# A change to a kernel

A Trainium2 kernel in raw Bass. Each change is traced through the code before it is run; then its result is given, and at the end why.

## The inputs

The reference program's inputs, by name, type and shape:

~~~text
L0_attn_u: float32 [4, 1024, 256]
L0_attn_in_w: float32 [256, 768]
L0_attn_in_b: float32 [768]
L0_attn_short_w: float32 [768, 3]
L0_attn_short_b: float32 [768]
L0_attn_mlp_w1: float32 [3, 64]
L0_attn_mlp_b1: float32 [64]
L0_attn_mlp_w2: float32 [64, 64]
L0_attn_mlp_b2: float32 [64]
L0_attn_mlp_w3: float32 [64, 64]
L0_attn_mlp_b3: float32 [64]
L0_attn_mlp_wo: float32 [64, 256]
L0_attn_freq: float32 [1, 64]
L0_attn_filt_bias: float32 [256]
L0_attn_out_w: float32 [256, 256]
L0_attn_out_b: float32 [256]
L0_ffn_w1: float32 [1024, 256]
L0_ffn_b1: float32 [1024]
L0_ffn_w2: float32 [256, 1024]
L0_ffn_b2: float32 [256]
L0_c: float32 [4, 256]
L0_wmod: float32 [256, 1536]
L1_attn_Wq: float32 [256, 1024]
L1_attn_Wk: float32 [256, 256]
L1_attn_Wv: float32 [256, 256]
L1_attn_Wo: float32 [1024, 256]
L1_ffn_Wr: float32 [256, 8]
L1_ffn_br: float32 [8]
L1_ffn_W1: float32 [8, 256, 256]
L1_ffn_b1: float32 [8, 256]
L1_ffn_W2: float32 [8, 256, 256]
L1_ffn_b2: float32 [8, 256]
L1_c: float32 [4, 256]
L1_wmod: float32 [256, 1536]
~~~

## The kernel

This version passes the check below. Parts that the changes do not touch are left out, as marked.

~~~python
from contextlib import ExitStack
import numpy as np
import concourse.bass as bass
from concourse import mybir
F32 = mybir.dt.float32
F32R = mybir.dt.float32r
U32 = mybir.dt.uint32
ALU = mybir.AluOpType
ACT = mybir.ActivationFunctionType
AX = mybir.AxisListType.X
P = 128
B, L, D = 4, 1024, 256
NT = L // P
ND = D // P
HALF = 512
NHALF = L // HALF
EPS = 1e-5
S = 256
NB = L // S
ST = S // P
# ... lines 21 to 27 left out
HEADS, KV, HD = 16, 4, 64
GQ = HEADS // KV
QCOL, KCOL, VCOL = 0, HEADS * HD, (HEADS + KV) * HD
QKV = (HEADS + 2 * KV) * HD
TURNS = 4 + 2 * (KV - 1)
# ... lines 33 to 40 stand in the diff
POOL_PAIRS = ((1, 1), (1, 2), (1, 3), (2, 2))
DVE_PAIRS = tuple(p for p in PAIRS if p not in POOL_PAIRS)
# ... lines 43 to 48 left out
def shape_constants():
# ... lines 50 to 57 left out
    tr = np.linspace(0.0, L - 1.0, L, dtype=np.float32)[:, None]
# ... lines 59 to 64 left out
    freqs = np.arange(L, dtype=np.float32)[:, None] * inv_freq[None, :]
    emb = np.concatenate([freqs, freqs], axis=-1)
    cos, sin = np.cos(emb)[:, 0::2], np.sin(emb)[:, 0::2]
# ... lines 68 to 74 stand in the diff
            return stack.enter_context(nc.sbuf_tensor(name, shape, dt))
        def sem(name):
            return es.enter_context(nc.semaphore(name))
        x = sb("x", [P, NT, D])
        ident = sb("ident", [P, P])
        wqkv = sb("wqkv", [P, 2, ND, QKV], F32R)
        wo = sb("wo", [P, HEADS * HD // P, D])
# ... lines 82 to 93 left out
        rows = sb("rows", [P, 2, D])
        alpha2 = sb("alpha2", [P, D])
# ... lines 96 to 104 stand in the diff
        var = sb("var", [P, NT])
        rstd = sb("rstd", [P, NT])
        hT = sb("hT", [P, 2, ND, L], F32R)
        hrow = sb("hrow", [P, NT, D])
        work = sb("work", [P, 4, HALF])
# ... lines 110 to 113 left out
        with ExitStack() as a:
# ... lines 115 to 148 left out
            with ExitStack() as a2:
                gfull = sb("gfull", [P, 4, HALF], F32, a2)
                gT = sb("gT", [P, 2, NH1, L], F32R, a2)
        with ExitStack() as a:
# ... lines 153 to 168 stand in the diff
                                             + NB * 2 * ST * D)
# ... lines 170 to 179 left out
        def turned(k):
            n = k if k < 4 else 2 + k % 2
# ... lines 182 to 195 stand in the diff
            h, g = (k // 2, 0) if k < 4 else (k % 2, k // 2 - 1)
            return q_scratch[g % 2, :, :, h * HALF:(h + 1) * HALF]
        ps = es.enter_context(nc.psum_tensor("ps", [P, 8, HALF], F32))
# ... lines 199 to 202 left out
        names = ["loaded", "loaded_filter", "loaded_c", "loaded_windows", "const_made", "filter_angle",
# ... lines 204 to 206 left out
                 "vrow_done", "prod_done", "y_dve", "y_pool", "yv_done", "gelu_done", "g_lo_done", "h_lo_done",
# ... lines 208 to 216 stand in the diff
            s[n] = sem(n)
        ready = [sem(f"ready{i}") for i in range(8)]
        freed = [sem(f"freed{i}") for i in range(8)]
        cleared = list(s.values()) + ready + freed
# ... lines 221 to 231 stand in the diff
            return (s["rope_done_dve"], k // 2 + 1) if k in (1, 3) else (s["rope_done"], k // 2 + 1 if k < 4 else k - 1)
        class Banks:
# ... lines 234 to 245 stand in the diff
                for q in range(b, b + n):
                    if self.owner[q] is not None:
                        pe.wait_ge(*self.owner[q])
                self.uses[b] += 1
                if until is None:
                    self.frees[b] += 1
                    until = (freed[b], self.frees[b])
                for q in range(b, b + n):
                    self.owner[q] = until
                self.chunk[key] = (b, self.uses[b])
                return b
            def wait(self, eng, key):
                b, use = self.chunk[key]
                eng.wait_ge(ready[b], use)
                return b
# ... lines 261 to 269 left out
        def _(pe):
            mm, tr = nc.tensor.matmul, nc.tensor.transpose
# ... lines 272 to 352 left out
            def project(k, col):
                for e in range(2):
                    b = bk.take(pe, ("rope", k, e), until=(s["rope_a"], 2 * k + e + 1))
                    h, c = k % 2 if k >= 4 else k // 2, col + e * P
                    split_mm(ps[:, b, :], lambda a, q: wqkv[:, a, q, c:c + P],
                             lambda a, q: hT[:, a, q, h * HALF:(h + 1) * HALF], ND).then_inc(ready[b], 1)
# ... lines 359 to 366 left out
            def score_rows(u, i):
                g, r, n = u // GQ, u % QRING, (i + 1) * P
                b = bk.take(pe, ("rows", u, i), 1 if n <= HALF else 2)
                if u == 0 and i % 4 == 0:
                    pe.wait_ge(s[f"first_rows{i // 4}"], 16 * 4)
                elif u and i == 0:
                    if u == 1:
                        pe.wait_ge(s["next_loaded"], 16 * 3)
                    pe.wait_ge(*q_loaded(u))
                    if u % GQ == 0:
                        pe.wait_ge(*k_loaded(g))
                for c in range(0, n, HALF):
                    e = min(n, c + HALF)
                    q = mm(ps[:, b + c // HALF, 0:e - c], qhh[:, r, i * P:(i + 1) * P], khl[:, g % 2, c:e],
                           start=True, stop=True)
                q.then_inc(ready[b], 1)
            def turn_maxima(u):
                b = bk.take(pe, ("nm", u), until=(s["nmr_done"], u + 1))
                pe.wait_ge(s["nm_done"], u + 1)
                tr(ps[0:NT, b, 0:P], nm[:, u % 2, :], ident[:, :]).then_inc(ready[b], 1)
# ... lines 387 to 419 stand in the diff
                    b = bk.take(pe, ("vrow", dt, h), until=(s["vrow_done"], dt * NHALF + h + 1), at=2 * dt + h)
                    for u in range(4):
                        i = tr(ps[:, b, u * P:(u + 1) * P], vx[:, dt, (4 * h + u) * P:(4 * h + u + 1) * P],
                               ident[:, :])
                    i.then_inc(ready[b], 1)
            def up_rows(n, e):
                for h in range(NHALF):
                    b = bk.take(pe, ("up", n, h), until=(s["conv_done"], n + 1), at=(2 * n + 4 * (n // 4)) % 8 + h)
                    split_mm(ps[:, b, :], lambda a, q: in_w[:, a, q, e * P:(e + 1) * P],
                             lambda a, q: hT[:, a, q, h * HALF:(h + 1) * HALF], ND).then_inc(ready[b], 1)
# ... lines 430 to 438 left out
            def inverse(ip):
                pe.wait_ge(s["y_dve"], DVE_PAIRS.index((3, 3) if ip else (0, 0)) + 1)
                pe.wait_ge(s["y_pool"], POOL_PAIRS.index((2, 2) if ip else (1, 1)) + 1)
                for dt in range(ND):
                    b = bk.take(pe, ("y", ip, dt))
                    for u in range(2):
                        blk = 2 * ip + u
# ... lines 446 to 463 left out
            with pe.Fori(0, B):
# ... lines 465 to 486 left out
                for t in range(0, NT, 2):
# ... lines 488 to 496 left out
                    i.then_inc(ready[b], 1)
# ... lines 498 to 504 left out
                project(3, QCOL)
                for i in range(NT):
                    score_rows(0, i)
                project_values(1)
# ... lines 509 to 556 stand in the diff
                normed(LN_MOE, 1)
                for k in range(TOPK):
                    pe.wait_ge(s["w1_split"], k + 1)
                    for h in range(NHALF):
                        if k == 0 and h:
                            h_ready(LN_MOE, h)
                        for n in range(ND):
                            b = bk.take(pe, ("moe1", k, h, n), until=(s["egelu_done"], (k * NHALF + h) * ND + n + 1))
                            split_mm(ps[:, b, :], lambda a, q: w1s[:, k, a, q, n * P:(n + 1) * P],
                                     lambda a, q: hT[:, a, q, h * HALF:(h + 1) * HALF], ND).then_inc(ready[b], 1)
# ... lines 567 to 578 left out
        def _(act):
            A = nc.scalar.activation
# ... lines 581 to 600 left out
            def normed(k, h, mod):
                for dt in range(ND):
                    n = (k * NHALF + h) * ND + dt
                    b = bk.wait(act, ("ln", k, h, dt))
# ... lines 605 to 613 left out
            part_ends(act, "scalar")
# ... lines 615 to 627 stand in the diff
                if u >= 2:
# ... lines 629 to 646 stand in the diff
                nc.scalar.dma_start(stored_at(k)[r:P], flat_split(k)[r:P]).then_inc(s[f"rest_stored{k // 2}"], 16)
            def load_next(h):
# ... lines 649 to 668 stand in the diff
                    A(vrow[:, 4 * h:4 * h + 4, dt * P:(dt + 1) * P],
                      ps[:, b, :].rearrange("p (t n) -> p t n", t=4), ACT.Copy).then_inc(s["vrow_done"], 1)
            with act.Fori(0, B):
                act.wait_ge(s["tap_made"], 1)
                for n, e in enumerate(E_ORDER):
# ... lines 674 to 678 left out
                    for h in range(NHALF):
                        b = bk.wait(act, ("up", n, h))
# ... lines 681 to 699 left out
                for h in range(NHALF):
                    high(2 * h)
                    high(2 * h + 1)
                    store_rest(2 * h)
                    load_next(h)
                    store_rest(2 * h + 1)
# ... lines 706 to 726 stand in the diff
                    act.wait_ge(s[f"expert_loaded{k}"], 16 * 3)
                    for h in range(NHALF):
                        for n in range(ND):
                            b = bk.wait(act, ("moe1", k, h, n))
# ... lines 731 to 736 left out
        def _(dve):
# ... lines 738 to 805 left out
            def h_low(k, h):
                for dt in range(ND):
                    n = (k * NHALF + h) * ND + dt
                    cols = slice(h * HALF, (h + 1) * HALF)
# ... lines 810 to 851 left out
            def rotate(k):
                cols = slice(0, HALF) if (k % 2 if k >= 4 else k // 2) == 0 else slice(HALF, L)
                for e in range(2):
                    b = bk.wait(dve, ("rope", k, e))
                    V.tensor_tensor(turned(k)[:, 2 * e:2 * e + 2, :], ps[:, b, :].unsqueeze(1).broadcast_to([P, 2, HALF]),
                                    rope[:, :, cols], ALU.mult).then_inc(s["rope_a"], 1)
# ... lines 858 to 863 left out
            def low(k):
                dve.wait_ge(s["rope_hi"], k + 1)
                V.tensor_tensor(split_of(k)[:, 1], turned(k)[:, 0:2, :], split_of(k)[:, 0].bitcast(F32), ALU.subtract)\
                    .then_inc(s["rope_lo"], 1)
            def row_maxima(u, i):
                n = (i + 1) * P
                b = bk.wait(dve, ("rows", u, i))
                v = (ps[:, b:b + 2, :].rearrange("p a n -> p (a n)") if n > HALF else ps[:, b, :])[:, 0:n]
                V.tensor_tensor_reduce(out=v, in0=v, in1=mrow[:, L - n:L], scale=1.0, scalar=-3e38, op0=ALU.add,
                                       op1=ALU.max, accum_out=mx[:, u % 2, i:i + 1]).then_inc(freed[b], 1)
# ... lines 874 to 889 stand in the diff
                    cols = slice(ip * HALF, (ip + 1) * HALF)
                    V.scalar_tensor_tensor(out=vx[:, dt, cols], in0=vx[:, dt, cols], scalar=filt_b[:, dt:dt + 1],
                                           in1=ps[:, b, :], op0=ALU.mult, op1=ALU.add).then_inc(freed[b], 1)
# ... lines 893 to 895 left out
            with dve.Fori(0, B) as bi:
# ... lines 897 to 899 left out
                for n, e in enumerate(E_ORDER):
                    dst = tapped(e)
                    b = bk.wait(dve, ("up", n, 1)) - 1
# ... lines 903 to 914 left out
                for n, (j, i) in enumerate(PAIRS):
# ... lines 916 to 919 left out
                    slot = 0 if pooled is None else 1 + pooled % 2
# ... lines 921 to 958 left out
                for h in range(NHALF):
                    for n in range(NH1):
# ... lines 961 to 963 left out
                        cols = slice(h * HALF, (h + 1) * HALF)
# ... lines 965 to 979 left out
                low(0)
                low(1)
                rotate(2)
                rotate(3)
# ... lines 984 to 1015 stand in the diff
                b = bk.wait(dve, ("router",))
# ... lines 1017 to 1020 left out
                V.max_index(topi[:, :], top[:, :], score[:, :]).then_inc(s["top_done"], 1)
# ... lines 1022 to 1041 left out
        def _(pool):
            G = nc.gpsimd
# ... lines 1044 to 1048 left out
            G.affine_select(out=ident[:, :], in_=ident[:, :], compare_op=ALU.not_equal, fill=1.0, base=0,
                            pattern=[[-1, P]], channel_multiplier=1)
            G.affine_select(out=mrow[:, L - P:L], in_=mrow[:, L - P:L], compare_op=ALU.is_ge, fill=MASKED, base=0,
                            pattern=[[-1, P]], channel_multiplier=1)
# ... lines 1053 to 1072 left out
            def add_bias(h, n):
                for t in range(4 * h, 4 * h + 4, 2):
                    q = G.tensor_tensor(x[:, t:t + 2, :], x[:, t:t + 2, :],
                                        terms[:, n, :].unsqueeze(1).broadcast_to([P, 2, D]), ALU.add)
                q.then_inc(s["bias_added"], 1)
            def normed_then_bias(k, h, n):
                normed(k, h)
# ... lines 1080 to 1089 stand in the diff
                G.tensor_tensor(r[:, 0, :], r[:, 0, :], r[:, 3, :], ALU.subtract)
                G.tensor_tensor(r[:, 1, :], r[:, 1, :], r[:, 2, :], ALU.add).then_inc(s["rope_done"], 1)
            with pool.Fori(0, B):
                pool.drain().then_inc(s["tap_made"], 1)
                for n, e in enumerate(E_ORDER):
                    pool.wait_ge(s["tap_done"], NHALF * n + 1)
                    v = tapped(e)[:, 0:2]
                    G.tensor_tensor(v, v, edge[:, e, :], ALU.add).then_inc(s["edge_done"], 1)
                    if n == 1:
                        pool.wait_ge(s["conv_done"], 2)
                        G.tensor_tensor(vx[:, 0, :], vx[:, 0, :], x1[:, :], ALU.mult).then_inc(s["vx_done"], 1)
# ... lines 1101 to 1109 left out
                for n, (j, i) in enumerate(POOL_PAIRS):
                    pool.wait_ge(s["prod_done"], n + 1)
                    if j == 1:
                        pool.wait_ge(s["y_dve"], DVE_PAIRS.index((0, i)) + 1)
# ... lines 1114 to 1121 left out
                for h in range(NHALF):
# ... lines 1123 to 1142 stand in the diff
                    normed(LN_NEXT, h)
# ... lines 1144 to 1154 left out
        def _(sp):
            dma = nc.sync.dma_start
# ... lines 1157 to 1205 left out
            with sp.Fori(0, B) as bi:
                sp.wait_ge(stored, 16)
                sp.sem_clear(stored)
                dma(x[:, :, :], d["x"][bass.ds(bi, 1), :, :].rearrange("a (t p) n -> p (a t) n", p=P))\
                    .then_inc(s["x_loaded"], 16)
                dma(gates[:, :, :].rearrange("p k n -> p (k n)"),
                    gate_scratch[bass.ds(bi, 1), :].broadcast_to([P, 4 * D])).then_inc(s["gates_loaded"], 16)
                def store(k):
                    sp.wait_ge(s["rope_lo"], k + 1)
                    dma(stored_at(k), flat_split(k)).then_inc(rope_stored(k)[0], 16)
                def load_key(g, cols, done):
                    one = k_scratch[g * 32:(g + 1) * 32, :, cols]
# ... lines 1218 to 1229 stand in the diff
                    one = flat_split(2 * h)[0:32]
                    dma(khl[0:HD, 0, cols].bitcast(F32), one[:, 0:2]).then_inc(s[f"first_rows{h}"], 16)
                    dma(khl[HD:P, 0, cols].bitcast(F32), one[:, 2:4]).then_inc(s[f"first_rows{h}"], 16)
                    sp.wait_ge(s["rope_lo"], 2 * h + 2)
                    two = flat_split(2 * h + 1)[0:32]
                    for half in (0, HD):
                        dma(qhh[half:half + HD, 0, cols].bitcast(F32), two[:, 0:2]).then_inc(s[f"first_rows{h}"], 16)
# ... lines 1237 to 1252 stand in the diff
                        last = 2 * GROUP_AT[u - 1] + 3
# ... lines 1254 to 1266 stand in the diff
                for k, one in enumerate(chosen):
                    dma(w1e[:, k, :, :], d["W1"][one].rearrange("e p q n -> p (e q) n")).then_inc(s[f"w1_loaded{k}"], 16)
                for k, one in enumerate(chosen):
                    for dst, src in ((w2e[:, k, :, :], d["W2"][one].rearrange("e p q n -> p (e q) n")),
                                     (b1e[:, k, :], d["b1"][one].rearrange("e p q -> p (e q)")),
                                     (b2e[:, k, :], d["b2"][one, :].broadcast_to([P, D]))):
                        dma(dst, src, allow_slow_non_contiguous=True).then_inc(s[f"expert_loaded{k}"], 16)
                dma(xn[:, :, :], d["x"][bass.ds((bi + 1) % B, 1), :, :].rearrange("a (t p) n -> p (a t) n", p=P))\
                    .then_inc(s["x_next_loaded"], 16)
                banks["batch"].wait(sp, ("out1", NT - 2))
                sp.wait_ge(weights_stored, 16 * 4)
# ... lines 1278 to 1289 left out
def layouts(v):
    g = {n: np.ascontiguousarray(v[n]) for n in v}
    tiles = lambda a, n: np.ascontiguousarray(a.reshape(n, P, -1).transpose(1, 0, 2))
    cols = lambda a: np.ascontiguousarray(a.reshape(-1, P).T)
# ... lines 1294 to 1303 left out
    o["wo"] = tiles(g["L1_attn_Wo"], HEADS * HD // P)
# ... lines 1305 to 1325 left out
def kernel(**inputs):
# ... lines 1327 to 1333 left out
    out = nc.dram_tensor("out", (B, L, D), F32, kind="ExternalOutput").ap()
    gate_scratch = nc.dram_tensor("gate_scratch", (B, 4 * D), F32, kind="Internal").ap()
    kf_scratch = nc.dram_tensor("kf_scratch", (P, NB * 2 * ST * D), F32, kind="Internal").ap()
# ... lines 1337 to 1343 stand in the diff
~~~

## The check

Each version is built for the chip and then run in the instruction-level simulator with its race detector on. The run must end, and the outputs must be finite and agree with the reference within bounds. A version can fail by a data race, a semaphore race, a deadlock, NaN or inf, wrong values, a read of memory that it has not written, or a refusal by the build. The simulator fills memory that was never written with NaN and refuses most reads of bytes that still belong to an earlier tile.

## Change 1, to the kernel above

~~~diff
--- before.py
+++ after.py
@@ -33,8 +33,16 @@
 SCALE = HD ** -0.5
 MASKED = -1e30
 QRING = 3
-GROUP_AT = {0: 1, GQ + 1: 2, 2 * GQ + 1: 3}
-PRING = 8
+GROUP_AT = {0: 1, GQ: 2, 2 * GQ: 3}
+PRING = 5
+FRING = 3
+BLOCKS = tuple((0, j) for j in range(4)) + tuple((1, j) for j in range(8))
+NBLK = len(BLOCKS)
+LAG = 4
+ROWS_AT = {0: (0, 1), 1: (2,), 2: (3,), 3: (4,), 4: (5,), 5: (6,), 6: (7,)}
+TURN_AT = 8
+POOL_LOW = BLOCKS[:6]
+DVE_LOW = BLOCKS[6:]
 EXPERTS, TOPK = 8, 2
 E_ORDER = (4, 2, 5, 3, 0, 1)
 PAIRS = ((0, 1), (1, 1), (0, 2), (1, 2), (0, 0), (0, 3), (1, 3), (2, 2), (2, 3), (3, 3))
@@ -68,7 +76,7 @@
     rope = np.tile(np.stack([cos.T, sin.T], axis=1), (P // (HD // 2), 1, 1))
     c = lambda a: np.ascontiguousarray(a, dtype=np.float32)
     return {"fwd": c(fwd), "inv": c(inv), "zT": c(z.T), "decay": c(decay), "rope": c(rope)}
-def adaln_hyena_binffn_gqa_moe(nc, d, out, gate_scratch, kf_scratch, q_scratch, k_scratch, scratch):
+def adaln_hyena_binffn_gqa_moe(nc, d, out, gate_scratch, kf_scratch, q_scratch, k_scratch, inverse_scratch, scratch):
     es = ExitStack()
     with es:
         def sb(name, shape, dt=F32, stack=es):
@@ -96,9 +104,9 @@
         modT = sb("modT", [P, 2, 4, ND, B])
         modb = sb("modb", [P, 2, 4, ND])
         modn = sb("modn", [P, 2, ND])
-        gates = sb("gates", [P, 4, D])
-        terms = sb("terms", [P, 3, D])
-        escale = sb("escale", [P, 2, D])
+        mix = sb("mix", [P, 9, D])
+        terms, gates, escale = mix[:, 0:3, :], mix[:, 4:8, :], mix[:, 3:9:5, :]
+        rb = mix[0:HD, 0:4, :].rearrange("p k n -> p (k n)")
         neghalf = sb("neghalf", [P, NT])
         stat = sb("stat", [P, NT, 6])
         mv = sb("mv", [P, NT, 2])
@@ -153,16 +161,19 @@
             with ExitStack() as a3:
                 oT = sb("oT", [P, HEADS * HD // P, L], F32, a3)
                 qhh = sb("qhh", [P, QRING, L], F32R, a3)
-                q2 = sb("q2", [HD + 1, QRING, L], F32R, a3)
+                q2 = sb("q2", [HD + 1, 2, L], F32R, a3)
                 khl = sb("khl", [P, 2, L], F32R, a3)
                 k2 = sb("k2", [HD + 1, 2, L], F32R, a3)
-                v1 = sb("v1", [P, KV, NT, HD + 1], F32, a3)
-                pT = sb("pT", [P, PRING, HALF], F32, a3)
-                orow = sb("orow", [P, NT, P], F32, a3)
+                vhi = sb("vhi", [P, KV, NT, HD + 1], F32R, a3)
+                vlo = sb("vlo", [P, KV, NT, HD + 1], F32R, a3)
+                phi = sb("phi", [P, PRING, HALF], F32R, a3)
+                plo = sb("plo", [P, PRING, HALF], F32R, a3)
+                pT = sb("pT", [P, FRING - 1, HALF], F32, a3)
                 mx = sb("mx", [P, 2, NT], F32, a3)
                 nm = sb("nm", [P, 2, NT], F32, a3)
                 nmr = sb("nmr", [NT, 2, P], F32R, a3)
-                den = sb("den", [P, 2, 4], F32, a3)
+                den = sb("den", [P, 2, NT], F32, a3)
+                rden = sb("rden", [P, 2, NT], F32, a3)
         with ExitStack() as a:
             skip = sb("skip", [P, 58 * 256], F32, a)
             assert skip.shape[1] * 4 >= 4 * (2 * ND * INNER + ND * HID + NH1 * D + ND * D + ST * 2 * S + 2 * ST * S
@@ -182,14 +193,18 @@
             return oT[:, 2 * n:2 * n + 2, :].rearrange("p a n -> p (a n)").rearrange("p (k n) -> p k n", n=HALF)
         def split_of(k):
             if k < 2:
-                whole = pT[:, 4 * k:4 * k + 4, :]
-            elif k % 2 == 0:
+                return (plo if k else phi)[:, 0:4, :].rearrange("p (a e) n -> p a e n", a=2)
+            elif k != 3:
                 whole = hrow[:, :, :].rearrange("p t n -> p (t n)").rearrange("p (x n) -> p x n", x=4)
             else:
                 whole = work[:, :, :]
             return whole.bitcast(F32R).rearrange("p (a e) n -> p a e n", a=2)
         def flat_split(k):
             return split_of(k).rearrange("p a e n -> p (a e) n").bitcast(F32)
+        osum = work[0:HD + 1, :, :].rearrange("p (u c) n -> p u (c n)", u=2)
+        def full(n):
+            r = n % FRING
+            return pT[:, r, :] if r < FRING - 1 else mix[:, 4:6, :].rearrange("p k n -> p (k n)")
         def stored_at(k):
             if k in (0, 2):
                 return k_scratch[:, :, k // 2 * HALF:(k // 2 + 1) * HALF]
@@ -208,9 +223,10 @@
                  "w1_split", "sgn_done", "raw_used", "loaded_raw", "l0_loaded", "rope_a", "rope_done", "rope_done_dve", "rope_hi",
                  "rope_lo", "rest_stored0", "rest_stored1", "rope_stored0", "rope_stored1", "first_rows0", "first_rows1", "first_cols", "next_loaded",
                  "q_loaded0",
-                 "q_loaded1", "q_loaded2", "k_loaded0", "k_loaded1", "v_done", "nm_done", "nmr_done", "m_loaded0",
-                 "m_loaded1", "m_loaded2",
-                 "exp_done", "masked_done", "o_done", "oT_done", "top_done", "w1_loaded0", "w1_loaded1",
+                 "q_loaded1", "q_loaded2", "q2_loaded0", "q2_loaded1", "k_loaded0", "k_loaded1", "v_done", "nm_done", "nmr_done", "m_loaded0",
+                 "m_loaded1", "v_high",
+                 "exp_done", "masked_done", "low_pool", "low_dve", "pv_done", "o_done", "sum_loaded", "inverse_done",
+                 "inverse_stored", "inverse_loaded", "oT_done", "top_done", "w1_loaded0", "w1_loaded1",
                  "expert_loaded0", "expert_loaded1", "egelu_done", "x_done"]
         s = {}
         for n in names:
@@ -221,11 +237,18 @@
         nums = [q.num for q in cleared]
         assert nums == list(range(nums[0], nums[0] + len(nums)))
         def m_loaded(u):
-            return s[f"m_loaded{u % QRING}"], 16 * (u // QRING + 1)
+            return s[f"m_loaded{u % 2}"], 16 * (u // 2 + 1)
         def q_loaded(u):
-            return s[f"q_loaded{u % QRING}"], 48 * (u // QRING + (u % QRING > 0))
+            return s[f"q_loaded{u % QRING}"], 32 * (u // QRING + (u % QRING > 0))
+        def q2_loaded(u):
+            return s[f"q2_loaded{u % 2}"], 16 * (u // 2 + u % 2)
         def k_loaded(g):
             return s[f"k_loaded{g % 2}"], 48 * (g // 2 + g % 2)
+        def low_made(n):
+            u, (c, j) = n // NBLK, BLOCKS[n % NBLK]
+            if (c, j) in POOL_LOW:
+                return s["low_pool"], len(POOL_LOW) * u + POOL_LOW.index((c, j)) + 1
+            return s["low_dve"], len(DVE_LOW) * u + DVE_LOW.index((c, j)) + 1
         def rope_stored(k):
             return s[f"rope_stored{k % 2}"], 16 * (k // 2 - 1)
         def rope_sum(k):
@@ -234,12 +257,13 @@
             def __init__(self):
                 self.reset()
             def reset(self):
+                self.low = 0
                 self.at, self.uses, self.frees, self.owner, self.chunk = 0, [0] * 8, [0] * 8, [None] * 8, {}
             def take(self, pe, key, n=1, until=None, at=None):
                 if at is None:
                     while self.at % n:
                         self.at += 1
-                    b = self.at % 8
+                    b = self.low + self.at % (8 - self.low)
                     self.at += n
                 else:
                     b = at
@@ -387,33 +411,37 @@
             def score_cols(u, c, j):
                 g, r = u // GQ, u % QRING
                 lo, hi = max(c * HALF, j * P), (c + 1) * HALF
-                b = bk.take(pe, ("cols", u, c, j), until=(s["exp_done"], 12 * u + 4 * c + j + 1))
+                b = bk.take(pe, ("cols", u, c, j), until=(s["exp_done"], NBLK * u + 4 * c + j + 1))
                 if c == 0 and j == 0:
-                    pe.wait_ge(*m_loaded(u))
                     if u == 0:
                         pe.wait_ge(s["first_cols"], 16 * 4)
+                    else:
+                        pe.wait_ge(*q2_loaded(u))
+                    pe.wait_ge(*m_loaded(u))
                 mm(ps[:, b, 0:hi - lo], khl[:, g % 2, j * P:(j + 1) * P], qhh[:, r, lo:hi], start=True, stop=False)
-                mm(ps[:, b, 0:hi - lo], k2[:, g % 2, j * P:(j + 1) * P], q2[:, r, lo:hi], start=False, stop=True)\
+                mm(ps[:, b, 0:hi - lo], k2[:, g % 2, j * P:(j + 1) * P], q2[:, u % 2, lo:hi], start=False, stop=True)\
                     .then_inc(ready[b], 1)
-            def values(u, c, i, b):
-                g = u // GQ
-                if i == 0 and u == 0:
-                    pe.wait_ge(s["v_done"], NT // 2)
-                pe.wait_ge(s["masked_done"], NT * u + i + 1)
-                for j in range(i + 1):
-                    lo = max(c * HALF, j * P)
-                    slot = (12 * u + 4 * c + j) % PRING
-                    q = mm(ps[:, b, (i % 4) * (HD + 1):(i % 4 + 1) * (HD + 1)],
-                           pT[:, slot, i * P - lo:(i + 1) * P - lo], v1[:, g, j, :],
-                           start=j == 0, stop=j == i)
-                return q
-            def turn_outputs(w):
-                for h in range(NHALF):
-                    b = bk.take(pe, ("o", w, h), until=(s["oT_done"], NHALF * w + h + 1))
-                    pe.wait_ge(s["o_done"], 4 * w + 2 + h + 1)
-                    for u in range(4):
-                        i = tr(ps[:, b, u * P:(u + 1) * P], orow[:, 4 * h + u, :], ident[:, :])
-                    i.then_inc(ready[b], 1)
+            def values(u, c, j):
+                g, n = u // GQ, NBLK * u + 4 * c + j
+                lo, hi = max(c * HALF, j * P), (c + 1) * HALF
+                if j == 0:
+                    bk.take(pe, ("pv", u, c), until=(s["o_done"], NHALF * u + c + 1), at=c)
+                    if u == c == 0:
+                        pe.wait_ge(s["v_done"], NT // 2)
+                if j * P >= c * HALF:
+                    pe.wait_ge(s["masked_done"], NT * u + j + 1)
+                else:
+                    pe.wait_ge(s["exp_done"], n + 1)
+                o = ps[0:HD + 1, c, lo - c * HALF:HALF]
+                high, low = phi[:, n % PRING, 0:hi - lo], plo[:, n % PRING, 0:hi - lo]
+                mm(o, vhi[:, g, j, :], high, start=j == 0, stop=False)
+                mm(o, vlo[:, g, j, :], high, start=False, stop=False)
+                pe.wait_ge(*low_made(n))
+                last = j == 4 * c + 3
+                i = mm(o, vhi[:, g, j, :], low, start=False, stop=last).then_inc(s["pv_done"], 1)
+                if last:
+                    pe.wait_ge(s["pv_done"], n + 1)
+                    pe.sem_inc(ready[c], 1)
             def gated_rows(dt):
                 pe.wait_ge(s["vx_done"], dt + 1)
                 for h in range(NHALF):
@@ -509,48 +537,44 @@
                 turn_maxima(0)
                 for k in (4, 5):
                     project(k, QCOL + GQ * HD)
+                bk.low = 2
                 for u in range(HEADS):
-                    w = u + 1
-                    for j in range(4):
-                        score_cols(u, 0, j)
-                    if u >= 2 and u % 2 == 0:
-                        turn_outputs(u // 2 - 1)
-                    if u and u in GROUP_AT:
-                        g = GROUP_AT[u]
-                        project(2 * g + 2, QCOL + g * GQ * HD)
-                        project(2 * g + 3, QCOL + g * GQ * HD)
-                    for j in range(4):
-                        score_cols(u, 1, j)
-                    b = bk.take(pe, ("pv", u, 0), until=(s["o_done"], 2 * u + 1))
-                    for i in range(4):
-                        if i == 3 and w < HEADS:
-                            for k in range(3):
-                                score_rows(w, k)
-                        q = values(u, 0, i, b)
-                    q.then_inc(ready[b], 1)
-                    if w < HEADS:
-                        for k in range(3, 4):
-                            score_rows(w, k)
-                    for j in range(4, NT):
-                        score_cols(u, 1, j)
-                        if w < HEADS:
-                            score_rows(w, j)
-                    b = bk.take(pe, ("pv", u, 1), until=(s["o_done"], 2 * u + 2))
-                    for i in range(4, NT):
-                        if i == 6 and w < HEADS:
-                            turn_maxima(w)
-                        q = values(u, 1, i, b)
-                    q.then_inc(ready[b], 1)
-                turn_outputs(HEADS // 2 - 1)
-                for t in range(0, NT, 2):
+                    for n, (c, j) in enumerate(BLOCKS):
+                        score_cols(u, c, j)
+                        if u and n == 4 and u in GROUP_AT:
+                            g = GROUP_AT[u]
+                            project(2 * g + 2, QCOL + g * GQ * HD)
+                            project(2 * g + 3, QCOL + g * GQ * HD)
+                        if u + 1 < HEADS:
+                            for i in ROWS_AT.get(n, ()):
+                                score_rows(u + 1, i)
+                            if n == TURN_AT:
+                                turn_maxima(u + 1)
+                        if NBLK * u + n >= LAG:
+                            values(u if n >= LAG else u - 1, *BLOCKS[n - LAG])
+                for n in range(NBLK - LAG, NBLK):
+                    values(HEADS - 1, *BLOCKS[n])
+                def attended(t, u, b, some):
+                    for q in some:
+                        i = mm(ps[:, b, u * D:(u + 1) * D], oT[:, q, (t + u) * P:(t + u + 1) * P], wo[:, q, :],
+                               start=q == 0 and (u == 0 or t >= 4), stop=q == HEADS // 2 - 1 and (u == 1 or t >= 4))
+                    return i
+                pe.wait_ge(s["oT_done"], HEADS - 2)
+                first = [(t, bk.take(pe, ("out1", t))) for t in (0, 2)]
+                for t, b in first:
+                    for u in range(2):
+                        attended(t, u, b, range(HEADS // 2 - 1))
+                pe.wait_ge(s["oT_done"], HEADS)
+                for t, b in first:
+                    attended(t, 0, b, (HEADS // 2 - 1,))
+                    attended(t, 1, b, (HEADS // 2 - 1,)).then_inc(ready[b], 1)
+                bk.low = 0
+                for t in (4, 6):
                     b = bk.take(pe, ("out1", t))
-                    pe.wait_ge(s["oT_done"], HEADS - 1 + t // 4)
                     for u in range(2):
                         if (t, u) == (NT - 2, 1):
                             route()
-                        for q in range(HEADS // 2):
-                            i = mm(ps[:, b, u * D:(u + 1) * D], oT[:, q, (t + u) * P:(t + u + 1) * P], wo[:, q, :],
-                                   start=q == 0, stop=q == HEADS // 2 - 1)
+                        i = attended(t, u, b, range(HEADS // 2))
                     i.then_inc(ready[b], 1)
                     if t == NT - 4:
                         normed(LN_MOE, 0)
@@ -615,13 +639,14 @@
             bk = banks["batch"]
             def high(k):
                 act.wait_ge(*rope_sum(k))
-                if k in (4, 5):
+                if k == 4:
                     act.wait_ge(s["rest_stored1"], 16 * 2)
                     act.wait_ge(s["first_rows1"], 16 * 4)
                     act.wait_ge(s["first_cols"], 16 * 4)
                     act.wait_ge(*q_loaded(1))
-                elif k >= 6:
-                    act.wait_ge(*rope_stored(k - 2))
+                    act.wait_ge(*q2_loaded(1))
+                if k >= 5:
+                    act.wait_ge(*rope_stored(k - 1))
                 A(split_of(k)[:, 0], turned(k)[:, 0:2, :], ACT.Copy).then_inc(s["rope_hi"], 1)
             def turn_maxima(u):
                 b = bk.wait(act, ("nm", u))
@@ -629,18 +654,24 @@
                     act.wait_ge(*m_loaded(u - 2))
                 A(nmr[:, u % 2, :], ps[0:NT, b, 0:P], ACT.Copy).then_inc(s["nmr_done"], 1)
             def exps(u, c, j):
-                n = 12 * u + 4 * c + j
-                lo = max(c * HALF, j * P)
+                n = NBLK * u + 4 * c + j
+                lo, hi = max(c * HALF, j * P), (c + 1) * HALF
                 b = bk.wait(act, ("cols", u, c, j))
-                if (c, j) == (0, 0) and u:
-                    bk.wait(act, ("pv", u - 1, 1))
-                if (u, c, j) == (0, 0, 0):
+                if n == 0:
                     act.wait_ge(s["rest_stored0"], 16 * 2)
                     act.wait_ge(s["next_loaded"], 16 * 3)
-                if (c, j) == (1, PRING - 4):
-                    bk.wait(act, ("pv", u, 0))
-                A(pT[:, n % PRING, 0:(c + 1) * HALF - lo], ps[:, b, 0:(c + 1) * HALF - lo], ACT.Exp, scale=SCALE)\
+                if n >= PRING:
+                    act.wait_ge(s["pv_done"], n - PRING + 1)
+                if n >= FRING:
+                    act.wait_ge(*low_made(n - FRING))
+                A(full(n)[:, 0:hi - lo], ps[:, b, 0:hi - lo], ACT.Exp, scale=SCALE)
+                A(phi[:, n % PRING, 0:hi - lo], ps[:, b, 0:hi - lo], ACT.Exp, scale=SCALE)\
                     .then_inc(s["exp_done"], 1)
+            def summed(u, c):
+                b = bk.wait(act, ("pv", u, c))
+                if c == 0 and u >= 2:
+                    act.wait_ge(s["oT_done"], u - 1)
+                A(osum[:, u % 2, c * HALF:(c + 1) * HALF], ps[0:HD + 1, b, :], ACT.Copy).then_inc(s["o_done"], 1)
             def store_rest(k):
                 act.wait_ge(s["rope_lo"], k + 1)
                 r = 32 if k % 2 == 0 else HD
@@ -649,20 +680,16 @@
                 act.wait_ge(s["rope_lo"], 2 * h + 2)
                 cols = slice(h * HALF, (h + 1) * HALF)
                 one = flat_split(2 * h + 1)[32:HD]
-                done = q_loaded(1)[0] if h else s["next_loaded"]
                 for half in (0, HD):
-                    nc.scalar.dma_start(qhh[half:half + HD, 1, cols].bitcast(F32), one[:, 0:2]).then_inc(done, 16)
-                nc.scalar.dma_start(q2[0:HD, 1, cols].bitcast(F32), one[:, 2:4]).then_inc(done, 16)
+                    nc.scalar.dma_start(qhh[half:half + HD, 1, cols].bitcast(F32), one[:, 0:2])\
+                        .then_inc(q_loaded(1)[0] if h else s["next_loaded"], 16)
+                nc.scalar.dma_start(q2[0:HD, 1, cols].bitcast(F32), one[:, 2:4])\
+                    .then_inc(q2_loaded(1)[0] if h else s["next_loaded"], 16)
             def value_rows(h):
                 for t in range(4 * h, 4 * h + 4, 2):
                     b = bk.wait(act, ("v", t))
-                    A(v1[:, :, t:t + 2, 0:HD].rearrange("p g t n -> p t g n"),
-                      ps[:, b, :].rearrange("p (t g n) -> p t g n", t=2, g=KV), ACT.Copy).then_inc(s["v_done"], 1)
-            def turn_outputs(w):
-                act.wait_ge(s["rope_lo"], 4 if w < 4 else TURNS)
-                for h in range(NHALF):
-                    b = bk.wait(act, ("o", w, h))
-                    A(oT[:, w, h * HALF:(h + 1) * HALF], ps[:, b, :], ACT.Copy).then_inc(s["oT_done"], 1)
+                    A(vhi[:, :, t:t + 2, 0:HD].rearrange("p g t n -> p t g n"),
+                      ps[:, b, :].rearrange("p (t g n) -> p t g n", t=2, g=KV), ACT.Copy).then_inc(s["v_high"], 1)
             def gated_rows(dt):
                 for h in range(NHALF):
                     b = bk.wait(act, ("vrow", dt, h))
@@ -706,21 +733,19 @@
                 value_rows(1)
                 turn_maxima(0)
                 for u in range(HEADS):
-                    w = u + 1
-                    for j in range(4):
-                        exps(u, 0, j)
-                    if u >= 2 and u % 2 == 0:
-                        turn_outputs(u // 2 - 1)
-                    k = 2 * GROUP_AT[u] + 2 if u in GROUP_AT else None
-                    for j in range(NT):
-                        if j == 4 and k:
-                            high(k)
-                        exps(u, 1, j)
-                    if w < HEADS:
-                        turn_maxima(w)
-                    if k:
-                        high(k + 1)
-                turn_outputs(HEADS // 2 - 1)
+                    for n, (c, j) in enumerate(BLOCKS):
+                        exps(u, c, j)
+                        if n == LAG and u:
+                            summed(u - 1, 1)
+                        if n == 5 and u in GROUP_AT:
+                            high(2 * GROUP_AT[u] + 2)
+                        if n == 8:
+                            summed(u, 0)
+                        if n == TURN_AT + 1 and u + 1 < HEADS:
+                            turn_maxima(u + 1)
+                    if u in GROUP_AT:
+                        high(2 * GROUP_AT[u] + 3)
+                summed(HEADS - 1, 1)
                 for h in range(NHALF):
                     normed(LN_MOE, h, modb[:, 1, 2:4])
                 for k in range(TOPK):
@@ -874,16 +899,31 @@
             def negate(u):
                 dve.drain()
                 V.tensor_scalar(nm[:, u % 2, :], mx[:, u % 2, :], -1.0, None, ALU.mult).then_inc(s["nm_done"], 1)
-            def normalise(u, c):
-                b = bk.wait(dve, ("pv", u, c))
-                v = ps[:, b, 0:4 * (HD + 1)].rearrange("p (i n) -> p i n", n=HD + 1)
-                V.reciprocal(den[:, c, :], v[:, :, HD])
-                dve.drain()
-                if u >= 2 and u % 2 == 0:
-                    dve.wait_ge(s["oT_done"], u)
-                V.tensor_tensor(orow[:, 4 * c:4 * c + 4, (u % 2) * HD:(u % 2 + 1) * HD], v[:, :, 0:HD],
-                                den[:, c, :].unsqueeze(2).broadcast_to([P, 4, HD]), ALU.mult)\
-                    .then_inc(s["o_done"], 1)
+            def value_low(h):
+                for t in range(4 * h, 4 * h + 4, 2):
+                    dve.wait_ge(s["v_high"], t // 2 + 1)
+                    b = bk.wait(dve, ("v", t))
+                    V.tensor_tensor(vlo[:, :, t:t + 2, 0:HD].rearrange("p g t n -> p t g n"),
+                                    ps[:, b, :].rearrange("p (t g n) -> p t g n", t=2, g=KV),
+                                    vhi[:, :, t:t + 2, 0:HD].rearrange("p g t n -> p t g n").bitcast(F32),
+                                    ALU.subtract).then_inc(s["v_done"], 1)
+            def score_low(u, c, j):
+                if j * P >= c * HALF:
+                    dve.wait_ge(s["masked_done"], NT * u + j + 1)
+                else:
+                    dve.wait_ge(s["exp_done"], NBLK * u + 4 * c + j + 1)
+                n, m = NBLK * u + 4 * c + j, HALF - max(0, j * P - c * HALF)
+                V.tensor_tensor(plo[:, n % PRING, 0:m], full(n)[:, 0:m], phi[:, n % PRING, 0:m].bitcast(F32), ALU.subtract)\
+                    .then_inc(s["low_dve"], 1)
+            def invert(u):
+                dve.wait_ge(s["sum_loaded"], 16 * (u + 1))
+                if u >= 2:
+                    dve.wait_ge(s["inverse_stored"], 16 * (u - 1))
+                V.reciprocal(rden[:, u % 2, :], den[:, u % 2, :]).then_inc(s["inverse_done"], 1)
+            def scale(u):
+                dve.wait_ge(s["inverse_loaded"], 16 * (u + 1))
+                V.tensor_tensor(oT[u % 2 * HD:(u % 2 + 1) * HD, u // 2, :], osum[0:HD, u % 2, :], rb[:, :], ALU.mult)\
+                    .then_inc(s["oT_done"], 1)
             def skip_and_gate(ip):
                 for dt in range(ND):
                     b = bk.wait(dve, ("y", ip, dt))
@@ -984,32 +1024,39 @@
                 turn_and_add(3)
                 low(2)
                 low(3)
+                value_low(0)
                 for i in range(NT):
                     row_maxima(0, i)
                 negate(0)
+                value_low(1)
                 rotate(4)
                 rotate(5)
                 for u in range(HEADS):
                     w = u + 1
                     k = 2 * GROUP_AT[u] + 2 if u in GROUP_AT else None
-                    if k and u:
-                        rotate(k)
-                        rotate(k + 1)
-                    if w < HEADS:
-                        for i in range(3):
-                            row_maxima(w, i)
-                    if k:
-                        low(k)
-                    normalise(u, 0)
-                    if w < HEADS:
-                        for i in range(3, NT):
-                            row_maxima(w, i)
-                        if w >= 2:
-                            dve.wait_ge(s["nmr_done"], w - 1)
-                        negate(w)
+                    for n, blk in enumerate(BLOCKS):
+                        if w < HEADS:
+                            for i in ROWS_AT.get(n, ()):
+                                row_maxima(w, i)
+                        if n == 4 and k and u:
+                            rotate(k)
+                            rotate(k + 1)
+                        if n == 4 and u:
+                            invert(u - 1)
+                        if n == 6 and w < HEADS:
+                            if w >= 2:
+                                dve.wait_ge(s["nmr_done"], w - 1)
+                            negate(w)
+                        if n == 7 and k:
+                            low(k)
+                        if blk in DVE_LOW:
+                            score_low(u, *blk)
+                        if n == 9 and u:
+                            scale(u - 1)
                     if k:
                         low(k + 1)
-                    normalise(u, 1)
+                invert(HEADS - 1)
+                scale(HEADS - 1)
                 add_to_x("out1", 0, gates[:, 2, :])
                 normed(LN_MOE, 0, x)
                 h_low(LN_MOE, 0)
@@ -1080,10 +1127,21 @@
                 pool.wait_ge(s["hrow_done"], k * NT + 4 * h + 4)
                 add_bias(h, n)
             def mask(u, c, j):
-                pool.wait_ge(s["exp_done"], 12 * u + 4 * c + j + 1)
-                v = pT[:, (12 * u + 4 * c + j) % PRING, 0:P]
+                pool.wait_ge(s["exp_done"], NBLK * u + 4 * c + j + 1)
+                n = NBLK * u + 4 * c + j
+                v, w = full(n)[:, 0:P], phi[:, n % PRING, 0:P]
+                G.affine_select(out=w, in_=w.bitcast(F32), compare_op=ALU.is_ge, fill=0.0, base=0, pattern=[[1, P]],
+                                channel_multiplier=-1)
                 G.affine_select(out=v, in_=v, compare_op=ALU.is_ge, fill=0.0, base=0, pattern=[[1, P]],
                                 channel_multiplier=-1).then_inc(s["masked_done"], 1)
+            def score_low(u, c, j):
+                if j * P >= c * HALF:
+                    pool.wait_ge(s["masked_done"], NT * u + j + 1)
+                else:
+                    pool.wait_ge(s["exp_done"], NBLK * u + 4 * c + j + 1)
+                n, m = NBLK * u + 4 * c + j, HALF - max(0, j * P - c * HALF)
+                G.tensor_tensor(plo[:, n % PRING, 0:m], full(n)[:, 0:m], phi[:, n % PRING, 0:m].bitcast(F32), ALU.subtract)\
+                    .then_inc(s["low_pool"], 1)
             def rotate(k):
                 pool.wait_ge(s["rope_a"], 2 * k + 2)
                 r = turned(k)
@@ -1123,20 +1181,23 @@
                     normed_then_bias(LN_FFN, h, 1)
                 for h in range(NHALF):
                     normed(LN_ATT, h)
-                G.memset(v1[:, :, :, HD:HD + 1], 1.0)
+                G.memset(vhi[:, :, :, HD:HD + 1].bitcast(F32), 1.0)
+                G.memset(vlo[:, :, :, HD:HD + 1].bitcast(F32), 0.0)
                 pool.drain()
                 G.memset(k2[HD:HD + 1, :, :].bitcast(F32), 1.0)
                 pool.drain()
                 for k in (0, 2):
                     rotate(k)
                 for u in range(HEADS):
-                    for j in range(4):
-                        mask(u, 0, j)
-                    if u in GROUP_AT:
-                        rotate(2 * GROUP_AT[u] + 2)
-                        rotate(2 * GROUP_AT[u] + 3)
-                    for j in range(4, NT):
-                        mask(u, 1, j)
+                    for n, (c, j) in enumerate(BLOCKS):
+                        if j * P >= c * HALF:
+                            mask(u, c, j)
+                        if (c, j) in POOL_LOW:
+                            score_low(u, c, j)
+                        if n == 4 and u in GROUP_AT:
+                            rotate(2 * GROUP_AT[u] + 2)
+                        if n == 8 and u in GROUP_AT:
+                            rotate(2 * GROUP_AT[u] + 3)
                 for h in range(NHALF):
                     normed(LN_MOE, h)
                 for h in range(NHALF):
@@ -1218,12 +1279,29 @@
                     dma(khl[0:HD, g % 2, cols].bitcast(F32), one[:, 0:2]).then_inc(done, 16)
                     dma(khl[HD:P, g % 2, cols].bitcast(F32), one[:, 2:4]).then_inc(done, 16)
                     dma(k2[0:HD, g % 2, cols].bitcast(F32), one[:, 0:2]).then_inc(done, 16)
-                def load_query(u, cols, done):
+                def load_query(u):
                     g, j, r = u // GQ, u % GQ, u % QRING
-                    one = q_scratch[g % 2, j * 32:(j + 1) * 32, :, cols]
+                    one = q_scratch[g % 2, j * 32:(j + 1) * 32]
                     for half in (0, HD):
-                        dma(qhh[half:half + HD, r, cols].bitcast(F32), one[:, 0:2]).then_inc(done, 16)
-                    dma(q2[0:HD, r, cols].bitcast(F32), one[:, 2:4]).then_inc(done, 16)
+                        dma(qhh[half:half + HD, r, :].bitcast(F32), one[:, 0:2]).then_inc(q_loaded(u)[0], 16)
+                def load_query_low(u):
+                    one = q_scratch[u // GQ % 2, u % GQ * 32:(u % GQ + 1) * 32]
+                    dma(q2[0:HD, u % 2, :].bitcast(F32), one[:, 2:4]).then_inc(q2_loaded(u)[0], 16)
+                def load_maxima(u):
+                    sp.wait_ge(s["nmr_done"], u + 1)
+                    dma(q2[HD:HD + 1, u % 2, :].bitcast(F32), nmr[:, u % 2, :].bitcast(F32))\
+                        .then_inc(m_loaded(u)[0], 16)
+                def load_sums(u):
+                    sp.wait_ge(s["o_done"], NHALF * (u + 1))
+                    dma(den[:, u % 2, :], osum[HD:HD + 1, u % 2, :]).then_inc(s["sum_loaded"], 16)
+                def spread_inverse(u):
+                    r = u % 2
+                    sp.wait_ge(s["inverse_done"], u + 1)
+                    dma(inverse_scratch[r:r + 1, :].rearrange("a (p k) -> p (a k)", p=P), rden[:, r, :])\
+                        .then_inc(s["inverse_stored"], 16)
+                    sp.wait_ge(s["inverse_stored"], 16 * (u + 1))
+                    sp.wait_ge(s["oT_done"], u) if u else None
+                    dma(rb[:, :], inverse_scratch[r:r + 1, :].broadcast_to([HD, L])).then_inc(s["inverse_loaded"], 16)
                 for h in range(NHALF):
                     cols = slice(h * HALF, (h + 1) * HALF)
                     sp.wait_ge(s["rope_lo"], 2 * h + 1)
@@ -1237,16 +1315,25 @@
                     dma(k2[0:HD, 0, cols].bitcast(F32), one[:, 0:2]).then_inc(s["first_cols"], 16)
                     dma(q2[0:HD, 0, cols].bitcast(F32), two[:, 2:4]).then_inc(s["first_cols"], 16)
                 every = slice(0, L)
+                load_maxima(0)
+                for half in range(2):
+                    sp.wait_ge(s[f"rest_stored{half}"], 16 * 2)
                 for u in range(HEADS):
                     g = u // GQ
-                    sp.wait_ge(s["nmr_done"], u + 1)
-                    if u >= QRING:
-                        sp.wait_ge(s["exp_done"], 12 * (u - QRING + 1))
-                    dma(q2[HD:HD + 1, u % QRING, :].bitcast(F32), nmr[:, u % 2, :].bitcast(F32))\
-                        .then_inc(m_loaded(u)[0], 16)
-                    if u == 0:
-                        for half in range(2):
-                            sp.wait_ge(s[f"rest_stored{half}"], 16 * 2)
+                    if u:
+                        sp.wait_ge(s["exp_done"], NBLK * u)
+                        if u + 1 < HEADS:
+                            load_query_low(u + 1)
+                    if u + 2 < HEADS:
+                        load_query(u + 2)
+                    if u % GQ == 0 and g + 1 < KV:
+                        load_key(g + 1, every, k_loaded(g + 1)[0])
+                    if u:
+                        load_sums(u - 1)
+                    if u + 1 < HEADS:
+                        load_maxima(u + 1)
+                    if u:
+                        spread_inverse(u - 1)
                     if u in GROUP_AT:
                         store(2 * GROUP_AT[u] + 2)
                     if u - 1 in GROUP_AT:
@@ -1254,13 +1341,8 @@
                         store(last)
                         for k in (last - 1, last):
                             sp.wait_ge(*rope_stored(k))
-                    w = u + 2
-                    if w < HEADS:
-                        if w >= QRING:
-                            sp.wait_ge(s["exp_done"], 12 * (w - QRING + 1))
-                        load_query(w, every, q_loaded(w)[0])
-                    if u % GQ == 0 and g + 1 < KV:
-                        load_key(g + 1, every, k_loaded(g + 1)[0])
+                load_sums(HEADS - 1)
+                spread_inverse(HEADS - 1)
                 sp.wait_ge(s["top_done"], 1)
                 chosen = [bass.ds(nc.sync.value_load(topi[0:1, k:k + 1], min_val=0, max_val=EXPERTS - 1), 1)
                           for k in range(TOPK)]
@@ -1337,7 +1419,8 @@
     scratch = {n: nc.dram_tensor(f"{n}_scratch", (P, w), F32, kind="Internal").ap()
                for n, w in (("in_w", 2 * ND * INNER), ("sgn1", ND * HID), ("sgn2", NH1 * D))}
     q_scratch = nc.dram_tensor("q_scratch", (2, P, 4, L), F32, kind="Internal").ap()
+    inverse_scratch = nc.dram_tensor("inverse_scratch", (2, L), F32, kind="Internal").ap()
     k_scratch = nc.dram_tensor("k_scratch", (P, 4, L), F32, kind="Internal").ap()
-    adaln_hyena_binffn_gqa_moe(nc, d, out, gate_scratch, kf_scratch, q_scratch, k_scratch, scratch)
+    adaln_hyena_binffn_gqa_moe(nc, d, out, gate_scratch, kf_scratch, q_scratch, k_scratch, inverse_scratch, scratch)
     r = run_bass_kernel_spmd(nc, [{f"in_{n}": a for n, a in arrays.items()}], core_ids=[0])
     return r.results[0]["out"]
~~~

### Trace

**Step 1. The diff, hunk by hunk.**
- Constants: `GROUP_AT` keys become 0, 4, 8; `PRING = 5`, `FRING = 3`; `BLOCKS`, `LAG`, `ROWS_AT`, `TURN_AT` and the low lists are added.
- `mix` [P,9,D] replaces `terms`, `gates` and `escale`; `rb` aliases rows 0:4.
- SBUF: `q2` has 2 slots; `vhi`, `vlo`, `phi`, `plo`, a small `pT` and `rden` appear; `v1` and `orow` go.
- `split_of` moves to `phi`/`plo` for k<2, and to `hrow` for every other k except 3; `osum` sits in `work`.
- Semaphores: `q2_loaded*`, `v_high`, `low_*`, `pv_done`, `sum_loaded` and `inverse_*` are added.
- `Banks` gets `low`, which reserves banks 0 and 1 for PV.
- PE: `values` produces transposed outputs; a new block loop; `attended`.
- ACT: two exps per block, `summed`, moved `high` and `turn_maxima`.
- DVE: `value_low`, `score_low`, `invert`, `scale`, a new order.
- Pool: two-buffer mask, `score_low`, moved rotates. SP: reordered loads, inverse spread through DRAM.

**Step 2. Space and aliases.** In the attention scope the old `q2`, `v1`, `pT`, `orow`, `den` took 12288+8320+16384+4096+32 = 41120 bytes. The new set takes 8192+16640+20480+4096+128 = 49536, growth of 8416. The total cannot be formed, since lines 82 to 93 are left out. `mix` is 9 rows, as 4+3+2 were. `full(2)` covers `gates` 0 and 1, while attention output uses `gates[:, 2, :]`, row 6, so that row survives. `rb` covers `terms` and `escale` 0; the lines that make `terms` are left out.

**Step 3. Is `work` free when `summed(0, 0)` writes it?** Its previous content is split 3, read by DMAs counted on `rest_stored1`, `first_rows1`, `first_cols`, `q_loaded1` and `q2_loaded1`. ACT waits on all of them in `high(4)` at n = 5, before `summed(0, 0)` at n = 8. The values hold: `q_loaded(1)` asks 32 (two DMAs), `q2_loaded(1)` asks 16 (one). This also frees `hrow`.

**Step 4. Rings and inverse path.** Exp n waits `pv_done` ≥ n-4 for `phi`/`plo` slot n%5 and `low_made(n-3)` for `full`. `summed(u, 0)` waits `oT_done` ≥ u-1, so `scale(u-2)` has left `osum`. `rb` is rewritten after `sp.wait_ge(s["oT_done"], u)`. `rden` is guarded by `inverse_stored` ≥ 16(u-1). These reuses are ordered.

**Step 5. Query loads.** `load_query_low(u+1)` follows `exp_done` ≥ 12u, so cols of u-1 are finished with slot (u+1)%2. For u = 14, `q2_loaded` asks 112; loads for 2, 4, ..., 14 give 7×16 = 112. `q_loaded(4)` asks 64; `load_next` gave 32 and `load_query(4)` adds 32. Counts match.

**Step 6. Bank order in an ordinary head.** With `low = 2`, a take gets bank `2 + at % 6`. Let a0 be `at` at the head's start, even. The takes are: n0 cols a0, rows0 a1, rows1 a2; n1 cols a3, rows2 a4; n2 cols a5, rows3 a6; n3 cols a7, rows4 a8-a9 (640 columns, two banks); n4 cols a10, pad, rows5 a12-a13; n5 cols a14, pad, rows6 a16-a17; n6 cols a18, pad, rows7 a20-a21; n7 a22; n8 a23 and nm a24; n9 to n11 a25 to a27. The next head starts at a28, even. An odd start gives 30 takes, ending even as well, so every head from u = 1 starts even. PV takes use `at=c` and leave `self.at` alone.

Each owner can be freed without the waiting take: for example rows5 waits for rows3 (a6) and cols3 (a7). DVE's `invert(u-1)` at n = 4 needs `summed(u-1, 1)` on ACT, which needs PE only as far as `score_cols(u, 1, 0)` and the values issued at n = 3. That closes for ordinary heads.

**Step 7. Bank order at u = 4, n = 4.** Now `u in GROUP_AT`, so PE runs `score_cols`, then `project(6, ...)`, `project(7, ...)`, and only then `score_rows(5, 5)`. The takes: cols a10; rope(6,0) a11; rope(6,1) a12; rope(7,0) a13; rope(7,1) a14. The owners of a11 to a14 are cols2, rows3, cols3 and rows4, all of which can be freed by then.

`score_rows(5, 5)` has n = 768 > 512, so it takes two banks: a15 is odd and is skipped, giving a16-a17. Their banks equal those of a10 and a11. The owner of a10's bank is cols4, freed by `exp_done`. The owner of a11's bank is rope(6,0), with `until=(s["rope_a"], 2 * k + e + 1)`, value 13. `take` loops over both banks and issues `pe.wait_ge(*self.owner[q])`.

**Step 8. Who raises `rope_a` to 13?** Only DVE's `rotate(k)` is shown to increment it, two per k; Pool's `pool.wait_ge(s["rope_a"], 2 * k + 2)` agrees with that count. After k = 0 to 5 it stands at 12. The thirteenth comes from `rotate(6)` on DVE at u = 4, n = 4. In that DVE step the first lines are `for i in ROWS_AT.get(n, ()): row_maxima(w, i)`, with `ROWS_AT[4] = (5,)`, and only afterwards `rotate(k)`.

`row_maxima(5, 5)` does `bk.wait(dve, ("rows", u, i))`, the ready of the very rows that PE has not issued. PE waits for `rope_a` 13; DVE waits for rows (5,5). Each engine issues its own waits in program order, and the Trainium skill's architecture page says the engines synchronise only through semaphores, so nothing else releases either one.

**Step 9. Does an escape exist?** Could the start parity shift the bank? Step 6 shows u = 4 always starts even, and the bank is taken modulo 6 relative to a0, so a17 meets a11 whatever a0 is. Could the rows be one bank? Only for i ≤ 3. Could u = 0 matter? `project(4)` and `project(5)` stand before the loop, and DVE rotates 4 and 5 before it too, so the first four heads after it run. The cycle forms at u = 4 of the first batch.

**Step 10. Remaining places.** `values(4, 0, 0)` comes after the blocked take. In `attended`, for t in (0, 2), the single start at u = 0 clears the bank's bits and u = 1 overwrites its own columns. The PSUM page of the Trainium skill states that a `first_mm` clears the whole bank's bits, which supports this form. `scale` has both inputs at partition 0.

**Step 11. Weighing.** No printed line shows an illegal operand, and the space total remains open. The one certain fault is the PE and DVE cycle at u = 4, n = 4: rows (5,5) need the bank of rope(6,0), and DVE frees that bank only after rows (5,5). It does not depend on timing. The forecast is a hang in the first batch.

Verdict before the run: it deadlocks (chance of passing: 4 in 100).

### Result

The version deadlocked.

~~~text
DeadlockException: Deadlock detected!
simulate(): machine quiescent with 27 timeline(s) still parked — deadlock:
  core 0 I-1467: parked on SemWait { wait: SyncWait { sync_type: semaphore, id: 148, ant_name: Some("rope_a"), wait_mode: sem_ge_imm, wait_value: Some(13), wait_reg: None }, receive_overhead_ns: 29 }
  core 0 I-3760: parked on SemWait { wait: SyncWait { sync_type: semaphore, id: 198, ant_name: Some("ready6"), wait_mode: sem_ge_imm, wait_value: Some(33), wait_reg: None }, receive_overhead_ns: 4 }
  core 0 I-5310: parked on SemWait { wait: SyncWait { sync_type: semaphore, id: 196, ant_name: Some("ready4"), wait_mode: sem_ge_imm, wait_value: Some(33), wait_reg: None }, receive_overhead_ns: 7 }
  core 0 I-6187: parked on SemWait { wait: SyncWait { sync_type: semaphore, id: 148, ant_name: Some("rope_a"), wait_mode: sem_ge_imm, wait_value: Some(14), wait_reg: None }, receive_overhead_ns: 35 }
[cut]
~~~

## Trying a fix

Steps 7 and 8 found this fault: I-1467 parked on `rope_a` 13 matches the bank wait of `score_rows(5, 5)`, and I-6187 on 14 matches Pool's `rotate(6)`. The message is cut. DVE must rotate before `row_maxima(5, 5)`; the same line order serves u = 8.

~~~diff
--- before.py
+++ after.py
@@ -1036,10 +1036,10 @@
                     k = 2 * GROUP_AT[u] + 2 if u in GROUP_AT else None
                     for n, blk in enumerate(BLOCKS):
+                        if n == 4 and k and u:
+                            rotate(k)
+                            rotate(k + 1)
                         if w < HEADS:
                             for i in ROWS_AT.get(n, ()):
                                 row_maxima(w, i)
-                        if n == 4 and k and u:
-                            rotate(k)
-                            rotate(k + 1)
                         if n == 4 and u:
                             invert(u - 1)
~~~

PE issues both projections before rows (5, 5), and their banks need only rows and columns finished at n = 3 or earlier, so DVE can rotate first and raise `rope_a` to 16. No count or allocation changes. Later takes, `high`, `low` and the stores close at u = 4 and 8. The remaining risk is a fault behind the hang, in the reuse of `mix` or in the output projection, where deciding lines are left out. Chance of passing: 77 in 100.

The patched version passed the check.

The pass confirms that rotating first removes the cycle at u = 4, and shows no further fault behind it in the check; the patched version was not run on a chip. The patch cures the fault by order alone: no wait, count or buffer changes, and the block pipeline stays. It gives up only DVE serving rows (5, 5), and (9, 5) at u = 8, ahead of the rotates.

## Why change 1 failed

The engine that frees a bank's owner must do so before it waits for the chunk that takes that bank. The rule comes from `take`, which makes PE wait on each owner, together with DVE's program order.

The kernel before the change had DVE run `rotate(k)` and `rotate(k + 1)` before its `row_maxima(w, i)` calls, the order in which PE issued the projections and the next head's rows. A chip would hang on the same waits (not run).

The trace in hindsight. The verdict was right, and so was its cause. Steps 7 and 8 decided it: bank reuse after six positions, owner value 13, and `row_maxima` ahead of `rotate`.

Step 6 is false in one number: "An odd start gives 30 takes, ending even". Recounted, an odd start uses 29 positions: the four two-bank rows each pad once, and nothing else pads. Odd plus 30 would end odd; plus 29 ends even, so the parity conclusion stands. Recounted and sound: 41120, 49536, 8416, 112, 64, and a16-a17 over a10 and a11.

Steps 2 and 11 leave the space total open because of left-out lines; the version reached simulation, so space is settled for the build. The deadlock did not test `attended` or the last heads; the pass of the patched version does.

To carry over. When a change reorders work on two engines sharing a rotating set of PSUM banks, list each take with its bank and owner, and check that the engine freeing the owner does so before it waits for the chunk taking that bank.
